# A change to a kernel

A Trainium2 kernel in raw Bass. Each change is traced through the code before it is run; then its result is given, and at the end why.

## The inputs

From the reference program:

~~~python
kernel_name = 'mk_sandwich_d1_jaxref_r2_dba93c'
_drawn_inputs = setup_inputs
def setup_inputs(seed: int=0):
    np.random.seed(seed)
    _w = jnp.asarray
    def _L0_attn_setup():
        import math
        import jax, jax.numpy as jnp
        import numpy as np
        B, S, D, H = (2, 1024, 512, 16)
        HD = D // H
        key = jax.random.key(seed)
        k1, k2, k3 = jax.random.split(key, 3)
        h = jax.random.normal(k1, (B, S, D), dtype=jnp.float32)
        Wqvk = jax.random.normal(k2, (D, 3 * D), dtype=jnp.float32) * (1.0 / math.sqrt(D))
        Wo = jax.random.normal(k3, (D, D), dtype=jnp.float32) * (1.0 / math.sqrt(D))
        return {'h': h, 'Wqvk': Wqvk, 'Wo': Wo}
    _L0_attn_in = _L0_attn_setup()
    def _L0_ffn_setup():
        import jax, jax.numpy as jnp
        import numpy as np
        B, S, D_MODEL, D_FF = (4, 1024, 512, 2048)
        def _quantum_transform(hidden, theta, w_real, w_imag):
            imag = w_imag * jnp.sin(theta + hidden * 0.1)
            quantum_phase = jnp.cos(theta) * w_real + jnp.sin(theta) * w_imag
            return hidden + quantum_phase * imag * 0.1
        key = jax.random.key(seed)
        ks = jax.random.split(key, 8)
        return {'x': jax.random.normal(ks[0], (B, S, D_MODEL), dtype=jnp.float32), 'W1': jax.random.normal(ks[1], (D_MODEL, D_FF), dtype=jnp.float32) * (1.0 / np.sqrt(D_MODEL)), 'b1': jnp.zeros((D_FF,), dtype=jnp.float32), 'quantum_phases': jax.random.normal(ks[2], (D_FF,), dtype=jnp.float32) * (2.0 * np.pi), 'quantum_weights_real': jax.random.normal(ks[3], (D_FF,), dtype=jnp.float32) * 0.1, 'quantum_weights_imag': jax.random.normal(ks[4], (D_FF,), dtype=jnp.float32) * 0.1, 'W2': jax.random.normal(ks[5], (D_FF, D_MODEL), dtype=jnp.float32) * (1.0 / np.sqrt(D_FF)), 'b2': jnp.zeros((D_MODEL,), dtype=jnp.float32)}
    _L0_ffn_in = _L0_ffn_setup()
    _d = {'L0_attn_h': _L0_attn_in['h'], 'L0_attn_Wqvk': _L0_attn_in['Wqvk'], 'L0_attn_Wo': _L0_attn_in['Wo'], 'L0_ffn_W1': _L0_ffn_in['W1'], 'L0_ffn_b1': _L0_ffn_in['b1'], 'L0_ffn_quantum_phases': _L0_ffn_in['quantum_phases'], 'L0_ffn_quantum_weights_real': _L0_ffn_in['quantum_weights_real'], 'L0_ffn_quantum_weights_imag': _L0_ffn_in['quantum_weights_imag'], 'L0_ffn_W2': _L0_ffn_in['W2'], 'L0_ffn_b2': _L0_ffn_in['b2']}
    _x0 = _d['L0_attn_h']
    _d['L0_attn_h'] = jax.random.normal(jax.random.fold_in(jax.random.key(seed), 1), (8, 1024, 512), dtype=_x0.dtype)
    del _x0
    return _d
def setup_inputs(seed=0):
    import zlib
    import numpy as np
    out = dict(_drawn_inputs(seed))
    spreads = {'L0_ffn_b1': (0.0, 0.1), 'L0_ffn_b2': (0.0, 0.1)}
    factors = {'L0_ffn_quantum_phases': 8.0,
     'L0_ffn_quantum_weights_real': 39.4,
     'L0_ffn_quantum_weights_imag': 8.0}
    for name, (base, spread) in spreads.items():
        noise = np.random.default_rng([zlib.crc32(name.encode()), seed]).standard_normal(out[name].shape)
        drawn = base * np.exp(spread * noise) if base else spread * noise
        out[name] = jnp.asarray(drawn.astype(out[name].dtype))
    for name, factor in factors.items():
        out[name] = (out[name] * factor).astype(out[name].dtype)
    return out
~~~

## The kernel

This version passes the check below. Parts that the changes do not touch are left out, as marked.

~~~python
import math
from contextlib import ExitStack
import concourse.bass as bass
from concourse import mybir
F32 = mybir.dt.float32
F32R = mybir.dt.float32r
BF16 = mybir.dt.bfloat16
F16 = mybir.dt.float16
I32 = mybir.dt.int32
ALU = mybir.AluOpType
ACT = mybir.ActivationFunctionType
AX_X = mybir.AxisListType.X
P = 128
BATCH, SEQ, D = 8, 1024, 512
HEADS, HD = 16, 32
FF = 2048
CH = 512
TPC = CH // P
KT = D // P
# ... lines 20 to 23 left out
EPS = 1e-5
# ... lines 25 to 31 left out
def split_weights(block, loads, raw, sem_loaded, sem_hi, sem_lo, after_loads=None, before_loads=None,
# ... lines 33 to 35 left out
    def _(sp):
        if before_loads:
            before_loads(sp)
        for n, (src, _at) in enumerate(loads):
            if n >= R:
                sp.wait_ge(sem_lo, n - R + 1)
            sp.dma_start(raw[n % R], src).then_inc(sem_loaded[n % R], 16)
        if after_loads:
            after_loads(sp)
    @block.scalar
    def _(act):
        for n, (_src, at) in enumerate(loads):
            act.wait_ge(sem_loaded[n % R], 16 * (n // R + 1))
            act.activation(at(0), raw[n % R], ACT.Copy).then_inc(sem_hi, 1)
        if last_scalar:
            last_scalar(act)
    @block.vector
    def _(dve):
        if first_vector:
            first_vector(dve)
        for n, (_src, at) in enumerate(loads):
            dve.wait_ge(sem_hi, n + 1)
            dve.tensor_tensor(at(1), raw[n % R], at(0).bitcast(F32), ALU.subtract).then_inc(sem_lo, 1)
def identity_matrix(pool, tile, sem):
    pool.memset(tile, 0.0).then_inc(sem, 1)
    pool.wait_ge(sem, 1)
    pool.affine_select(out=tile, in_=tile, compare_op=ALU.not_equal, fill=1.0, base=0,
                       pattern=[[-1, P]], channel_multiplier=1).then_inc(sem, 1)
def qkv_phase(nc, x, w_qvk, qk_parts, v_parts):
# ... lines 65 to 71 left out
    with ctx:
        def sb(name, shape, dt=F32):
            return ctx.enter_context(nc.sbuf_tensor(name, shape, dt))
        def sem(name):
            return ctx.enter_context(nc.semaphore("q_" + name))
        w = sb("q_w", [P, 2, KT, 3 * D], F32R)
        raw = sb("q_raw", [P, KT, 3 * D])
        xin = sb("q_x", [P, 2, TPC, D])
# ... lines 80 to 85 left out
        half = sb("q_half", [P, TPC])
        eps = sb("q_eps", [P, TPC])
        ident = sb("q_ident", [P, P])
# ... lines 89 to 92 left out
        pt = ctx.enter_context(nc.psum_tensor("q_pt", [P, 2, CH], F32))
        pm = ctx.enter_context(nc.psum_tensor("q_pm", [P, BANKS, CH], F32))
        w_loaded = [sem(f"w_loaded{n}") for n in range(KT)]
        w_hi, w_lo = sem("w_hi"), sem("w_lo")
        ident_set, half_set = sem("ident_set"), sem("half_set")
        x_loaded = [sem(f"x_loaded{e}") for e in range(2)]
        stats_done, mv_done, normed = sem("stats_done"), sem("mv_done"), sem("normed")
        ve_done, rstd_done = sem("ve_done"), sem("rstd_done")
        tr_done, tr_hi, tr_lo = sem("tr_done"), sem("tr_hi"), sem("tr_lo")
# ... lines 102 to 106 left out
        with nc.Block() as wblock:
# ... lines 108 to 114 left out
            def _(pool):
                identity_matrix(pool, ident[:, :], ident_set)
                pool.memset(half[:, :], -0.5).then_inc(half_set, 1)
                pool.memset(eps[:, :], EPS).then_inc(half_set, 1)
                pool.memset(zeros[:, :, :], 0.0).then_inc(half_set, 1)
                pool.memset(vstage[:, :, :, 0, HD:VF], 1.0).then_inc(half_set, 1)
                pool.memset(vstage[:, :, :, 1:VP, HD:VF], 0.0).then_inc(half_set, 1)
        with nc.Block() as block:
            @block.sync
            def _(sp):
                def load(n, e):
                    sp.dma_start(xin[:, e], x_v[n]).then_inc(x_loaded[e], 16)
                def store(i, e):
                    n = 2 * i + e
                    for m in range(QK):
                        sp.wait_ge(qk_lo, QK * n + m + 1 + QK)
                        sp.dma_start(qk_parts[i, m].rearrange("l p t -> p l t")[:, :, e * CH:(e + 1) * CH],
                                     stage[:, m % STAGE].bitcast(F32)).then_inc(stored[m % STAGE], 16)
                    sp.wait_ge(v_out, TPC * n + TPC + TPC)
                    sp.dma_start(v_parts[i].rearrange("(c t p) f -> c p t f", p=P, t=TPC)[e],
                                 vstage[:, :, :, :, :].rearrange("p t h a f -> p t (h a f)")).then_inc(v_stored, 16)
                for s in (*stored, v_stored):
                    sp.sem_inc(s, START)
                with sp.Fori(0, BATCH - 1) as i:
                    for e in range(2):
                        sp.wait_ge(tr_done, KT * (2 * i + e) + KT)
                        load(2 * i + e + 2, e)
                        store(i, e)
                for e in range(2):
                    store(BATCH - 1, e)
                for s in stored:
                    sp.wait_ge(s, 16 * (QK // STAGE) * NCH + START)
                sp.wait_ge(v_stored, 16 * NCH + START)
            @block.gpsimd
            def _(pool):
                def rstd_of(n, e):
                    pool.wait_ge(mv_done, n + 1)
                    pool.tensor_tensor(ve[:, e], mv[:, e, :, 1], eps[:, :], ALU.add).then_inc(ve_done, 1)
                    pool.wait_ge(ve_done, n + 1)
                    pool.tensor_tensor(rstd[:, e], ve[:, e], half[:, :], ALU.pow).then_inc(rstd_done, 1)
                def v_low_parts(n):
                    for t in range(TPC):
                        m = TPC * n + t
                        pool.wait_ge(v_rest, m + 1 + TPC)
                        pool.tensor_tensor(vstage[:, t, :, 1, 0:HD], vrest[:, t % 2], zeros[:, :, :], ALU.add
                                           ).then_inc(v_second, 1)
                        pool.wait_ge(v_second, m + 1)
                        pool.tensor_tensor(vstage[:, t, :, 2, 0:HD], vrest[:, t % 2], vstage[:, t, :, 1, 0:HD],
                                           ALU.subtract).then_inc(v_out, 1)
                rstd_of(0, 0)
                with pool.Fori(0, BATCH - 1) as i:
                    for e in range(2):
                        rstd_of(2 * i + e + 1, 1 - e)
                        v_low_parts(2 * i + e)
                rstd_of(NCH - 1, 1)
                for n in (NCH - 2, NCH - 1):
                    v_low_parts(n)
            @block.vector
            def _(dve):
                dve.sem_inc(qk_lo, QK)
                dve.sem_inc(v_rest, TPC)
                def ln_stats(n, e, turn):
                    dve.wait_ge(x_loaded[e], 16 * turn)
# ... lines 178 to 191 left out
                def transposed_lo(n, e, k):
                    dve.wait_ge(tr_hi, KT * n + k + 1)
                    dve.tensor_tensor(xT[:, e, 1, k, :], pt[:, k % 2, :], xT[:, e, 0, k, :].bitcast(F32),
                                      ALU.subtract).then_inc(tr_lo, 1)
                def chunk(i, e, last):
# ... lines 197 to 199 left out
                    for kind, m in SCHED:
# ... lines 201 to 203 left out
                        elif m < QK:
                            dve.wait_ge(qk_hi, QK * n + m + 1)
                            dve.tensor_tensor(stage[:, m % STAGE, 1], pm[:, m % BANKS, :],
                                              stage[:, m % STAGE, 0].bitcast(F32), ALU.subtract).then_inc(qk_lo, 1)
                        else:
# ... lines 209 to 211 left out
                            dve.tensor_tensor(vrest[:, t % 2], pm[:, m % BANKS, :].rearrange("p (h f) -> p h f", f=HD),
                                              vstage[:, t, :, 0, 0:HD], ALU.subtract).then_inc(v_rest, 1)
# ... lines 214 to 225 left out
            def _(act):
                act.sem_inc(v_out, TPC)
                def transposed_hi(n, e, k):
                    act.wait_ge(tr_done, KT * n + k + 1)
                    act.activation(xT[:, e, 0, k, :], pt[:, k % 2, :], ACT.Copy).then_inc(tr_hi, 1)
# ... lines 231 to 255 left out
            def _(pe):
                def transposes(n, e, k, first=False):
                    if not (first and k < 2):
                        pe.wait_ge(tr_lo, KT * n + k - 1)
# ... lines 260 to 264 left out
                def output(n, e, m):
# ... lines 266 to 272 left out
                    if m == 0:
                        pe.wait_ge(tr_lo, KT * n + KT)
# ... lines 275 to 308 left out
        for half in range(i // TPC + 1):
# ... lines 310 to 313 left out
LAG = 6
# ... lines 315 to 330 left out
        self.before, self.this, self.after = before, this, after
# ... lines 332 to 343 left out
        for m, (this, before) in enumerate(zip(*self.wo_at)):
# ... lines 345 to 378 left out
def attention_phase(nc, x, w_o, qk_parts, v_parts, x1):
# ... lines 380 to 382 left out
    PR, HR, YR = 5, 10, 4
    LIFT = 8 * math.log(2)
    ctx = ExitStack()
    with ctx:
        def sb(name, shape, dt=F32):
            return ctx.enter_context(nc.sbuf_tensor("a_" + name, shape, dt))
        def ps(name, shape):
            return ctx.enter_context(nc.psum_tensor("a_" + name, shape, F32))
        def sem(name):
            return ctx.enter_context(nc.semaphore("a_" + name))
# ... lines 393 to 400 left out
        ident = sb("ident", [P, P])
# ... lines 402 to 413 left out
        half = sb("half", [P, 1])
        eps = sb("eps", [P, 1])
# ... lines 416 to 421 left out
        w_loaded = [sem(f"w_loaded{n}") for n in range(KT)]
        w_hi, w_lo = sem("w_hi"), sem("w_lo")
        const = sem("const")
# ... lines 425 to 449 left out
        with nc.Block() as wblock:
# ... lines 451 to 463 left out
            def _(pool):
                identity_matrix(pool, ident[:, :], const)
                pool.memset(identb[:, :], 0.0).then_inc(const, 1)
                pool.memset(mask_q[:, :], 0.0).then_inc(const, 1)
                pool.memset(mask_k[:, :], 0.0).then_inc(const, 1)
                pool.wait_ge(const, 5)
                pool.affine_select(out=identb[:, :], in_=identb[:, :], compare_op=ALU.not_equal, fill=1.0, base=0,
                                   pattern=[[-1, P]], channel_multiplier=1)
                pool.affine_select(out=mask_q[:, :], in_=mask_q[:, :], compare_op=ALU.is_ge, fill=MASKED, base=0,
                                   pattern=[[-1, P]], channel_multiplier=1)
                pool.affine_select(out=mask_k[:, :], in_=mask_k[:, :], compare_op=ALU.is_ge, fill=MASKED, base=0,
                                   pattern=[[1, P]], channel_multiplier=-1)
                pool.memset(half[:, :], -0.5)
                pool.memset(eps[:, :], EPS)
                pool.memset(minus[:, :], -1.0)
                pool.memset(lift[:, :], LIFT).then_inc(const, 1)
                for b in range(2):
                    pool.wait_ge(const, 6 + b)
                    pool.memset(kp[b][KQ:KM, :, :].bitcast(F32), 1.0).then_inc(const, 1)
        with nc.Block() as block:
# ... lines 484 to 493 left out
            def _(sp):
                x1_v = x1.rearrange("b (t p) d -> b t p d", p=P)
# ... lines 496 to 499 left out
                def run(i, stage):
                    for u, k in stage.slots:
# ... lines 502 to 516 left out
                        for b, t in stage.tiles(u, k, WO_STORE):
                            sp.wait_ge(y_done, QT * (i + b) + t + 1)
                            sp.dma_start(x1_v[i + b + 2, t], y[:, t % YR, :]).then_inc(y_stored[t % YR], 16)
# ... lines 520 to 534 left out
            def _(pe):
                def piece(b, bank, m):
                    i, half_, heads, n = PIECES[m]
                    diagonal = half_ == i // TPC
                    for s, h in enumerate(heads):
                        last = pe.matmul(pw[:, bank, s * n:(s + 1) * n], qp[b][0:KQ, h, i * P:(i + 1) * P],
                                         kp[b][0:KQ, h, half_ * CH:half_ * CH + n], start=True, stop=not diagonal)
                        if diagonal:
                            last = pe.matmul(pw[:, bank, (s + 1) * n - P:(s + 1) * n], identb[:, :], mask_q[:, :],
                                             start=False, stop=True)
                    return last
# ... lines 546 to 589 left out
                def weigh(i, u, k, t):
                    c, j = STEPS[k]
                    b, v = u % 2, UNITS * i + u
                    first = first_query(k) // P
# ... lines 594 to 627 left out
            def _(act):
                def exponentials(i, u, k):
                    v, off = UNITS * i + u, first_query(k)
                    wait(act, lo_done, NS * v + k - PR + 1)
                    act.wait_ge(st_done, NS * v + k + 1)
                    act.activation(prob[:, k % PR, :, off:QC], pst[:, k % 2, :, off:QC], ACT.Exp, scale=SCALE,
                                   bias=lift[:, :]).then_inc(exp_done, 1)
                def high(i, u, k):
                    v, off = UNITS * i + u, first_query(k)
                    act.wait_ge(exp_done, NS * v + k + 1)
                    wait(act, pv_done, NS * v + k - HR + 1)
                    act.activation(prob_hi[:, k % HR, :, off:QC], prob[:, k % PR, :, off:QC], ACT.Copy
                                   ).then_inc(hi_done, 1)
                def wo_norm(i, t):
                    act.wait_ge(small_done, 4 * (QT * i + t) + 4)
                    act.activation(y[:, t % YR, :], y[:, t % YR, :], ACT.Identity, bias=small[:, t % YR, 3:4],
                                   scale=small[:, t % YR, 1:2]).then_inc(y_norm, 1)
                def run(i, stage):
                    for u, k in stage.slots:
                        if stage.this:
                            exponentials(i, u, k)
                        e = stage.earlier(u, k, 1)
                        if e:
                            high(i, *e)
                        for b, t in stage.tiles(u, k, WO_NORM):
                            wo_norm(i + b, t)
                run_all(act, run)
            @block.vector
            def _(dve):
                def maxima(i, at, before, what, unit, m, bank):
                    dve.wait_ge(work_done, before + at + 1)
                    if what == "piece":
# ... lines 660 to 662 left out
                        dve.tensor_reduce(out, src, AX_X, ALU.max).then_inc(released, 1)
# ... lines 664 to 667 left out
                    else:
# ... lines 669 to 671 left out
                        dve.tensor_scalar(nm[:, 0, :], src, -1.0, None, ALU.mult).then_inc(nm_hi, 1)
                        dve.wait_ge(nm_hi, v + 1)
                        dve.scalar_tensor_tensor(nm[:, 1, :], src, -1.0, nm[:, 0, :].bitcast(F32), ALU.mult,
                                                 ALU.subtract).then_inc(released, 1)
                def sums(i, u, c, t):
# ... lines 677 to 679 left out
                    dve.tensor_reduce(osum[:, t], acc[:, t, 0:HPG * VH].rearrange("p (h a f) -> p h f a", a=VP, f=VF),
                                      AX_X, ALU.add).then_inc(acc_read, 1)
                def normalise(i, u, c):
                    n = NC * (UNITS * i + u) + c
                    dve.wait_ge(acc_read, TQ * (n + 1))
                    dve.reciprocal(rden[:, :, :], osum[:, :, :, HD]).then_inc(rden_done, 1)
# ... lines 686 to 689 left out
                def turned(i, u, c, at, before, bank):
# ... lines 691 to 694 left out
                    dve.tensor_tensor(oT[:, 1, u % UNITS, cols], pw[:, bank, 0:QC],
                                      oT[:, 0, u % UNITS, cols].bitcast(F32), ALU.subtract).then_inc(released, 1)
# ... lines 697 to 732 left out
            def _(pool):
                def low(i, u, k):
                    v, off = UNITS * i + u, first_query(k)
                    pool.wait_ge(hi_done, NS * v + k + 1)
                    pool.tensor_tensor(prob_lo[:, k % HR, :, off:QC], prob[:, k % PR, :, off:QC],
                                       prob_hi[:, k % HR, :, off:QC], ALU.subtract).then_inc(lo_done, 1)
                def wo_small(i, t):
# ... lines 740 to 742 left out
                    pool.tensor_tensor(small[:, s, 0:1], mv[:, s, 1:2], eps[:, :], ALU.add).then_inc(small_done, 1)
                    pool.wait_ge(small_done, c + 1)
                    pool.tensor_tensor(small[:, s, 1:2], small[:, s, 0:1], half[:, :], ALU.pow).then_inc(small_done, 1)
# ... lines 746 to 751 left out
                def wo_add(i, t):
# ... lines 753 to 755 left out
                    pool.tensor_tensor(y[:, s, :], y[:, s, :], xr[:, t % 2, :], ALU.add).then_inc(y_done, 1)
# ... lines 757 to 766 left out
def ffn_phase(nc, x1, w1, b1, phases, w_real, w_imag, w2, b2, out):
    TWO_PI = 2 * math.pi
    TURN = 6.283185
    PI_IN = 3.1415925
    SLOPE = 0.1
    ROUND = 1.5 * 2 ** 23
    C1 = 201 / 32
    C2 = round((TWO_PI - C1) * 2 ** 20) / 2 ** 20
    C3 = TWO_PI - C1 - C2
    NF = FF // P
    HB = 3
    AR = 2
    XS = 32.0
    ROOM = 1 / 256
# ... lines 781 to 786 stand in the diff
    ctx = ExitStack()
    with ctx:
        def sb(name, shape, dt=F32):
            return ctx.enter_context(nc.sbuf_tensor("f_" + name, shape, dt))
        def sem(name):
            return ctx.enter_context(nc.semaphore("f_" + name))
        w1s = sb("w1", [P, 2, KT, FF], F16)
        w2s = sb("w2", [P, 2, NF, D], F16)
        raw = sb("raw", [P, 8, FF])
        xT = sb("xT", [P, 2, 2, KT, CH], F16)
        xin = sb("x", [P, 2, TPC, D])
        work = sb("work", [P, TPC, D])
        act_r = sb("act", [P, AR, 2, CH], F16)
        hidden_work = sb("hidden_work", [P, 4, CH])
        arg = hidden_work[:, 0:2]
# ... lines 802 to 808 stand in the diff
        coef = sb("coef", [P, NF])
# ... lines 810 to 817 stand in the diff
        stats = sb("stats", [P, 2, TPC, 6])
        seen = sb("seen", [P, 1])
        mv = sb("mv", [P, 2, TPC, 2])
        ve = sb("ve", [P, 2, TPC])
        rstd = sb("rstd", [P, 2, TPC])
        half = sb("half", [P, TPC])
        eps = sb("eps", [P, 2, TPC])
        ph = ctx.enter_context(nc.psum_tensor("f_ph", [P, HB, CH], F32))
        pt = ctx.enter_context(nc.psum_tensor("f_pt", [P, CH], F32))
        py = ctx.enter_context(nc.psum_tensor("f_py", [P, TPC, D], F32))
        w_loaded = [sem(f"w_loaded{n}") for n in range(8)]
        w_hi, w_lo = sem("w_hi"), sem("w_lo")
        const, vec_loaded, b2_loaded = sem("const"), sem("vec_loaded"), sem("b2_loaded")
        vec_turned, vec_step, trig = sem("vec_turned"), sem("vec_step"), sem("trig")
        top_turned, top_spread = sem("top_turned"), sem("top_spread")
        x_loaded = [sem(f"x_loaded{e}") for e in range(2)]
        stats_done, mv_done, ve_done, rstd_done = sem("stats_done"), sem("mv_done"), sem("ve_done"), sem("rstd_done")
        normed, tr_done, tr_hi, tr_lo = sem("normed"), sem("tr_done"), sem("tr_hi"), sem("tr_lo")
# ... lines 836 to 840 left out
        x1_v = x1[2:BATCH + 2].rearrange("b (c t p) d -> (b c) p t d", p=P, t=TPC)
        out_v = out.rearrange("b (c t p) d -> (b c) p t d", p=P, t=TPC)
        b2_rows = b2.rearrange("(o d) -> o d", o=1).broadcast_to([P, D])
        def bank_of(f):
            return f % HB if f < NF - 1 else 1
        def freed_at(n, f):
            back = {0: -3, 1: 0, 2: -1, NF - 1: NF - 2}.get(f, f - HB + 1)
            return (max(NF * n + back, 0) if isinstance(n, int) else NF * n + back) + START
        def piece(n, part):
# ... lines 850 to 954 stand in the diff
                def load(n, e):
                    sp.dma_start(xin[:, e], x1_v[n]).then_inc(x_loaded[e], 16)
                def finish(n):
# ... lines 958 to 963 stand in the diff
                        finish(2 * i + e)
                        load(2 * i + e + 2, e)
                for e in range(2):
                    finish(2 * (BATCH - 1) + e)
                sp.wait_ge(y_stored, 16 * NCH + START)
            @block.gpsimd
            def _(pool):
                def rstd_of(number, which):
                    pool.wait_ge(mv_done, number + 1)
# ... lines 973 to 978 stand in the diff
                    rstd_of(2 * n, 0)
                    rstd_of(2 * n + 1, 1)
                rstd_of(2 * NCH - 2, 0)
                rstd_of(2 * NCH - 1, 0)
            @block.vector
            def _(dve):
                def statistics(number, which, src):
                    for t in range(TPC):
                        last = dve.bn_stats(stats[:, which, t, :], src[:, t, :])
                    last.then_inc(stats_done, 1)
                    dve.wait_ge(stats_done, number + 1)
                    dve.tensor_copy(seen[:, :], stats[:, which, 0, 0:1])
                    for t in range(TPC):
                        last = dve.bn_aggr(mv[:, which, t, :], stats[:, which, t, :])
                    last.then_inc(mv_done, 1)
                def scale(number, which, dst, src, done):
                    dve.wait_ge(rstd_done, number + 1)
                    for t in range(TPC):
                        last = dve.tensor_scalar(dst[:, t, :], src[:, t, :], mv[:, which, t, 0:1],
                                                 rstd[:, which, t:t + 1], ALU.subtract, ALU.mult)
                    last.then_inc(done, 1)
                def transposed_lo(n, e, k):
                    dve.wait_ge(tr_hi, KT * n + k + 1)
                    dve.scalar_tensor_tensor(xT[:, e, 1, k, :], pt[:, :], XS, xT[:, e, 0, k, :], ALU.mult, ALU.subtract
                                             ).then_inc(tr_lo, 1)
                def post_read(n):
                    dve.wait_ge(tr_done, KT * min(n + 2, NCH) if isinstance(n, int) else KT * (n + 2))
                    for t in range(TPC):
                        dve.wait_ge(w2_done, TPC * n + t + 1 + START)
                        dve.tensor_tensor(work[:, t, :], py[:, t, :], b2s[:, :], ALU.add).then_inc(y_read, 1)
# ... lines 1009 to 1011 left out
                def post_residual(n, e, number):
                    scale(number, 0, work, work, y_normed)
                    dve.wait_ge(y_normed, n + 1)
                    dve.tensor_tensor(work[:, :, :], work[:, :, :], xin[:, e], ALU.add).then_inc(y_final, 1)
                def activate_lo(F, s, r):
                    dve.wait_ge(act_hi, F + 1)
                    dve.tensor_tensor(act_r[:, r, 1, :], arg[:, s, :], act_r[:, r, 0, :], ALU.subtract
                                      ).then_inc(act_lo, 1)
                def chunk(i, e, first, last):
                    n = 2 * i + e
                    number = 2 * n
                    for f in range(NF):
                        F = NF * n + f
                        s = f % 2
                        if f == READ_AT and not first:
                            post_read(n - 1)
                        dve.wait_ge(arg_done, F + 1)
                        dve.tensor_scalar(whole[:, s, :], arg[:, s, :], ROUND, -ROUND, ALU.add, ALU.add
                                          ).then_inc(whole_done, 1)
                        dve.wait_ge(whole_done, F + 1)
                        dve.tensor_tensor(whole[:, s, :], arg[:, s, :], whole[:, s, :], ALU.subtract
# ... lines 1033 to 1038 stand in the diff
                        if f == POST_AT[0] and not first:
                            post_stats(n - 1, number)
                        if f == POST_AT[1] and not first:
                            post_residual(n - 1, 1 - e, number)
                        if f == STATS_AT and not last:
                            dve.wait_ge(x_loaded[1 - e], 16 * (i + 1 + e))
                            statistics(number + 1, 1, xin[:, 1 - e])
                        if f == APPLY_AT and not last:
                            if not first:
                                dve.wait_ge(y_stored, 16 * n + START)
# ... lines 1049 to 1061 stand in the diff
                    for e in range(2):
                        chunk(i, e, False, False)
                for e in range(2):
                    chunk(BATCH - 1, e, False, e == 1)
                activate_lo(NF * NCH - 1, (NF - 1) % 2, (NF - 1) % AR)
# ... lines 1067 to 1071 left out
            def _(act):
                def transposed_hi(n, e, k):
                    act.wait_ge(tr_done, KT * n + k + 1)
                    act.activation(xT[:, e, 0, k, :], pt[:, :], ACT.Identity, scale=XS).then_inc(tr_hi, 1)
                def activate(n, f, F, s, r):
                    act.wait_ge(q_done, F + 1 + START)
                    act.activation(arg[:, s, :], whole[:, s, :], ACT.Relu, bias=vec[:, 0, f:f + 1]
                                   ).then_inc(relu_done, 1)
                    if f >= AR:
                        act.wait_ge(w2_used, (NF - 1) * n + f - AR + 1)
                    elif f == 0:
                        act.wait_ge(w2_used, (NF - 1) * n)
# ... lines 1084 to 1087 left out
                def chunk(i, e, first, last):
                    n = 2 * i + e
                    for f in range(NF):
                        F = NF * n + f
                        s = f % 2
                        act.wait_ge(h_done, F + 1)
                        if f >= 2 or not first:
                            act.wait_ge(act_lo, F - 1 + START)
                        act.activation(arg[:, s, :], ph[:, bank_of(f), :], ACT.Identity, bias=turn0[:, f:f + 1],
                                       scale=fold[:, 0:1]).then_inc(arg_done, 1)
                        if f >= 1:
                            activate(n, f - 1, F - 1, 1 - s, (f - 1) % AR)
                        elif not first:
                            activate(n - 1, NF - 1, F - 1, 1 - s, (NF - 1) % AR)
                        act.wait_ge(frac_done, F + 1)
# ... lines 1103 to 1110 stand in the diff
                    for e in range(2):
                        chunk(i, e, False, False)
                for e in range(2):
                    chunk(BATCH - 1, e, False, e == 1)
                activate(NCH - 1, NF - 1, NF * NCH - 1, (NF - 1) % 2, (NF - 1) % AR)
            @block.tensor
            def _(pe):
                def transposes(n, e, k, first=False):
                    if not (first and k == 0):
                        pe.wait_ge(tr_lo, KT * n + k)
                    if k == 0:
                        pe.wait_ge(normed, n + 1)
                    for t in range(TPC):
                        last = pe.transpose(pt[:, t * P:(t + 1) * P], work[:, t, k * P:(k + 1) * P], ident[:, :])
                    last.then_inc(tr_done, 1)
                def hidden(n, e, f):
                    pe.wait_ge(q_done, freed_at(n, f))
                    if f == 0:
                        pe.wait_ge(tr_lo, KT * n + KT)
# ... lines 1130 to 1134 left out
                def output(n, f):
                    pe.wait_ge(act_lo, NF * n + f + 1 + START)
                    if f == 0:
                        pe.wait_ge(y_read, TPC * n + START)
                    for t in range(TPC):
                        for j, (a, b) in enumerate(PASSES):
                            last = pe.matmul(py[:, t, :], act_r[:, f % AR, b, t * P:(t + 1) * P], w2s[:, a, f, :],
                                             start=(f == 0 and j == 0), stop=(f == NF - 1 and j == len(PASSES) - 1))
                        if f == NF - 1:
                            last.then_inc(w2_done, 1)
                    if f < NF - 1:
                        last.then_inc(w2_used, 1)
                def chunk(i, e, first, last):
                    n = 2 * i + e
                    for f in range(NF):
                        hidden(n, e, f)
# ... lines 1151 to 1163 stand in the diff
                    for e in range(2):
                        chunk(i, e, False, False)
                for e in range(2):
                    chunk(BATCH - 1, e, False, e == 1)
                for f in range(NF - LAG, NF):
                    output(NCH - 1, f)
def layer(nc, x, w_qvk, w_o, w1, b1, phases, w_real, w_imag, w2, b2, out):
    qk_parts = nc.dram_tensor("qk_parts", [BATCH, 2 * GROUPS, 2, P, SEQ], F32, kind="Internal").ap()
    v_parts = nc.dram_tensor("v_parts", [BATCH, SEQ, VROW], BF16, kind="Internal").ap()
    x1 = nc.dram_tensor("x1", [BATCH + 2, SEQ, D], F32, kind="Internal").ap()
    qkv_phase(nc, x, w_qvk, qk_parts, v_parts)
    attention_phase(nc, x, w_o, qk_parts, v_parts, x1)
    ffn_phase(nc, x1, w1, b1, phases, w_real, w_imag, w2, b2, out)
# ... lines 1177 to 1197 left out
~~~

## The check

Each version is built for the chip and then run in the instruction-level simulator with its race detector on. The run must end, and the outputs must be finite and agree with the reference within bounds. A version can fail by a data race, a semaphore race, a deadlock, NaN or inf, wrong values, a read of memory that it has not written, or a refusal by the build. The simulator fills memory that was never written with NaN and refuses most reads of bytes that still belong to an earlier tile. The race detector takes semaphore waits and drains, with what follows from them, as order. Queue order serves between TensorE's matmuls and transposes, except in the row-tile case below; on another engine it does not order a compute instruction's write after an earlier compute instruction's read, whatever the distance. It also counts as data races, when nothing orders them, two engines on one PSUM bank and 32-partition quadrant, reads included; two matmuls from different row tiles of one tiling mode into one bank and quadrant; and two Pool instructions in which different Q7 cores both read or both write the same 16 partitions, the cores being counted from each operand's start partition. A wait on an engine's compute instruction covers its earlier compute instructions. Most reads of SBUF or PSUM bytes last written under another tensor's name are refused, padding included.

## Change 1, to the kernel above

~~~diff
--- before.py
+++ after.py
@@ -781,6 +781,8 @@
     EXPONENT = 0x7F800000
     TINY = 2.0 ** -60
     LAG = 2
+    TOP = (23, 39)
+    SCALED = (28, 44)
     READ_AT, POST_AT = 2, (3, 5)
     STATS_AT, APPLY_AT = 7, 9
     TR_AT = {11: 0, 12: 1, 13: 2, 14: 3}
@@ -802,7 +804,7 @@
         whole = hidden_work[:, 2:4]
         b2s = sb("b2", [P, D])
         ident = sb("ident", [P, P])
-        ones = sb("ones", [2, P])
+        ones = sb("ones", [1, P])
         vec_rows = sb("vec_rows", [4 * NF, P])
         vec = sb("vec", [P, 4, NF])
         tmp = sb("tmp", [P, 12, NF])
@@ -810,8 +812,7 @@
         turn0 = sb("turn0", [P, NF])
         amax = sb("amax", [P, 2, 6])
         top = sb("top", [P, 2])
-        top_row = sb("top_row", [2, 1])
-        top_diag = sb("top_diag", [2, 2])
+        top_row = sb("top_row", [1, 2])
         pow2 = sb("pow2", [P, 2])
         scale_w = sb("scale_w", [P, 2])
         fold = sb("fold", [P, 4])
@@ -850,105 +851,6 @@
             if n < KT:
                 return w1s[:, part, n, :]
             return w2s[:, part, 4 * (n - KT):4 * (n - KT) + 4, :].rearrange("p k d -> p (k d)")
-        with nc.Block() as wblock:
-            @wblock.sync
-            def _(sp):
-                for n, v in enumerate((b1, phases, w_real, w_imag)):
-                    sp.dma_start(vec_rows[n * NF:(n + 1) * NF, :], v.rearrange("(f p) -> f p", p=P)
-                                 ).then_inc(vec_loaded, 16)
-                for n in range(KT):
-                    sp.dma_start(raw[:, n, :], w1[n * P:(n + 1) * P, :]).then_inc(w_loaded[n], 16)
-                for g in range(NF // 4):
-                    sp.dma_start(raw[:, KT + g, :].rearrange("p (k d) -> p k d", k=4),
-                                 w2.rearrange("(g k p) d -> g p k d", k=4, p=P)[g]).then_inc(w_loaded[KT + g], 16)
-                sp.dma_start(xin[:, 0], x1_v[0]).then_inc(x_loaded[0], 16)
-                sp.dma_start(b2s[:, :], b2_rows).then_inc(b2_loaded, 16)
-            @wblock.vector
-            def _(dve):
-                steps = [0]
-                def then(ins):
-                    steps[0] += 1
-                    ins.then_inc(vec_step, 1)
-                    dve.wait_ge(vec_step, steps[0])
-                bias, th, wr, wi = (vec[:, n, :] for n in range(4))
-                turns, thr, sin_a, cos_a, over, sin_t, cos_t = (tmp[:, n, :] for n in range(7))
-                dve.wait_ge(const, 5)
-                dve.wait_ge(vec_turned, 1)
-                then(dve.tensor_copy(vec[:, :, :].rearrange("p v f -> p (v f)"), pt[:, 0:4 * NF]))
-                then(dve.tensor_scalar(turns, th, 1 / TWO_PI, ROUND, ALU.mult, ALU.add))
-                then(dve.tensor_scalar(turns, turns, -ROUND, None, ALU.add))
-                then(dve.scalar_tensor_tensor(thr, turns, -C1, th, ALU.mult, ALU.add))
-                then(dve.scalar_tensor_tensor(thr, turns, -C2, thr, ALU.mult, ALU.add))
-                then(dve.scalar_tensor_tensor(thr, turns, -C3, thr, ALU.mult, ALU.add))
-                then(dve.tensor_scalar(sin_a, thr, PI_IN, -PI_IN, ALU.min, ALU.max))
-                then(dve.tensor_scalar(cos_a, thr, math.pi / 2, None, ALU.add))
-                then(dve.tensor_scalar(over, cos_a, PI_IN, -TWO_PI, ALU.is_gt, ALU.mult))
-                then(dve.tensor_tensor(cos_a, cos_a, over, ALU.add))
-                then(dve.tensor_scalar(cos_a, cos_a, PI_IN, -PI_IN, ALU.min, ALU.max))
-                then(dve.scalar_tensor_tensor(turn0[:, :], bias, SLOPE, thr, ALU.mult, ALU.add))
-                then(dve.tensor_scalar(turn0[:, :], turn0[:, :], 1 / TWO_PI, None, ALU.mult))
-                dve.wait_ge(trig, 2)
-                then(dve.tensor_tensor(cos_t, cos_t, wr, ALU.mult))
-                then(dve.tensor_tensor(sin_t, sin_t, wi, ALU.mult))
-                then(dve.tensor_tensor(cos_t, cos_t, sin_t, ALU.add))
-                then(dve.tensor_tensor(cos_t, cos_t, wi, ALU.mult))
-                then(dve.tensor_scalar(coef[:, :], cos_t, SLOPE, None, ALU.mult))
-                dve.tensor_reduce(fold[:, 0:1], coef[:, :], AX_X, ALU.max, apply_absolute_value=True)
-                then(dve.tensor_reduce(fold[:, 1:2], bias, AX_X, ALU.max, apply_absolute_value=True))
-                then(dve.tensor_scalar(amax[:, 0, 4:6], fold[:, 0:2], ROOM, None, ALU.mult))
-                then(dve.memset(amax[:, 1, 4:6], 0.0))
-                for n in range(8):
-                    dve.wait_ge(w_loaded[n], 16)
-                    last = dve.tensor_reduce(amax[:, n // KT, n % KT:n % KT + 1], raw[:, n, :], AX_X, ALU.max,
-                                             apply_absolute_value=True)
-                then(last)
-                then(dve.tensor_reduce(top[:, :], amax[:, :, :], AX_X, ALU.max))
-                dve.wait_ge(top_turned, 1)
-                then(dve.tensor_reduce(top_row[:, :], pt[0:2, 0:P], AX_X, ALU.max))
-                then(dve.tensor_scalar(top_diag[:, :], ident[0:2, 0:2], top_row[:, 0:1], None, ALU.mult))
-                dve.wait_ge(top_spread, 1)
-                then(dve.tensor_copy(pow2[:, :], pt[:, 0:2]))
-                then(dve.tensor_scalar(pow2[:, :].bitcast(I32), pow2[:, :].bitcast(I32), EXPONENT, None,
-                                       ALU.bitwise_and))
-                then(dve.tensor_scalar(pow2[:, :], pow2[:, :], 2.0, TINY, ALU.mult, ALU.max))
-                then(dve.reciprocal(scale_w[:, :], pow2[:, :]))
-                then(dve.tensor_scalar(fold[:, 0:1], pow2[:, 0:1], SLOPE / TWO_PI / XS, None, ALU.mult))
-                then(dve.tensor_scalar(fold[:, 1:2], scale_w[:, 0:1], XS, None, ALU.mult))
-                then(dve.tensor_tensor(fold[:, 2:3], fold[:, 1:2], scale_w[:, 1:2], ALU.mult))
-                then(dve.tensor_tensor(fold[:, 3:4], fold[:, 2:3], fold[:, 2:3], ALU.mult))
-                then(dve.tensor_scalar(coef[:, :], coef[:, :], fold[:, 1:2], None, ALU.mult))
-                then(dve.tensor_scalar(bias, bias, fold[:, 1:2], None, ALU.mult))
-                then(dve.tensor_scalar(eps[:, 0, :], eps[:, 0, :], fold[:, 3:4], None, ALU.mult))
-                dve.wait_ge(b2_loaded, 16)
-                then(dve.tensor_scalar(b2s[:, :], b2s[:, :], fold[:, 2:3], None, ALU.mult))
-                for n in range(8):
-                    dve.wait_ge(w_hi, n + 1)
-                    dve.scalar_tensor_tensor(piece(n, 1), raw[:, n, :], scale_w[:, n // KT:n // KT + 1], piece(n, 0),
-                                             ALU.mult, ALU.subtract).then_inc(w_lo, 1)
-            @wblock.scalar
-            def _(act):
-                act.wait_ge(vec_step, 11)
-                act.activation(tmp[:, 5, :], tmp[:, 2, :], ACT.Sin).then_inc(trig, 1)
-                act.activation(tmp[:, 6, :], tmp[:, 3, :], ACT.Sin).then_inc(trig, 1)
-                act.wait_ge(vec_step, 29)
-                for n in range(8):
-                    act.activation(piece(n, 0), raw[:, n, :], ACT.Identity, scale=scale_w[:, n // KT:n // KT + 1]
-                                   ).then_inc(w_hi, 1)
-            @wblock.tensor
-            def _(pe):
-                pe.wait_ge(vec_loaded, 64)
-                pe.wait_ge(const, 5)
-                pe.transpose(pt[:, 0:4 * NF], vec_rows[:, :], ident[0:4 * NF, 0:4 * NF]).then_inc(vec_turned, 1)
-                pe.wait_ge(vec_step, 23)
-                pe.transpose(pt[0:2, 0:P], top[:, :], ident[:, :]).then_inc(top_turned, 1)
-                pe.wait_ge(vec_step, 25)
-                pe.matmul(pt[:, 0:2], ones[:, :], top_diag[:, :], start=True, stop=True).then_inc(top_spread, 1)
-            @wblock.gpsimd
-            def _(pool):
-                identity_matrix(pool, ident[:, :], const)
-                pool.memset(half[:, :], -0.5).then_inc(const, 1)
-                pool.memset(eps[:, :, :], EPS).then_inc(const, 1)
-                pool.memset(ones[:, :], 1.0).then_inc(const, 1)
         with nc.Block() as block:
             @block.sync
             def _(sp):
@@ -958,6 +860,16 @@
                     sp.wait_ge(y_final, n + 1)
                     sp.dma_start(out_v[n], work[:, :, :]).then_inc(y_stored, 16)
                 sp.sem_inc(y_stored, START)
+                for n, v in enumerate((b1, phases, w_real, w_imag)):
+                    sp.dma_start(vec_rows[n * NF:(n + 1) * NF, :], v.rearrange("(f p) -> f p", p=P)
+                                 ).then_inc(vec_loaded, 16)
+                for n in range(KT):
+                    sp.dma_start(raw[:, n, :], w1[n * P:(n + 1) * P, :]).then_inc(w_loaded[n], 16)
+                load(0, 0)
+                for g in range(NF // 4):
+                    sp.dma_start(raw[:, KT + g, :].rearrange("p (k d) -> p k d", k=4),
+                                 w2.rearrange("(g k p) d -> g p k d", k=4, p=P)[g]).then_inc(w_loaded[KT + g], 16)
+                sp.dma_start(b2s[:, :], b2_rows).then_inc(b2_loaded, 16)
                 load(1, 1)
                 with sp.Fori(0, BATCH - 1) as i:
                     for e in range(2):
@@ -973,6 +885,11 @@
                     pool.tensor_tensor(ve[:, which], mv[:, which, :, 1], eps[:, which, :], ALU.add).then_inc(ve_done, 1)
                     pool.wait_ge(ve_done, number + 1)
                     pool.tensor_tensor(rstd[:, which], ve[:, which], half[:, :], ALU.pow).then_inc(rstd_done, 1)
+                identity_matrix(pool, ident[:, :], const)
+                pool.memset(half[:, :], -0.5).then_inc(const, 1)
+                pool.memset(eps[:, :, :], EPS).then_inc(const, 1)
+                pool.memset(ones[:, :], 1.0).then_inc(const, 1)
+                pool.wait_ge(const, 5)
                 rstd_of(0, 1)
                 rstd_of(1, 1)
                 with pool.Fori(1, NCH - 1) as n:
@@ -1033,6 +950,8 @@
                                           ).then_inc(frac_done, 1)
                         if f >= 1 or not first:
                             activate_lo(F - 1, 1 - s, (f - 1) % AR)
+                        if first and f < KT:
+                            weight_lo(KT + f)
                         dve.wait_ge(sin_done, F + 1)
                         dve.scalar_tensor_tensor(whole[:, s, :], arg[:, s, :], coef[:, f:f + 1], ph[:, bank_of(f), :],
                                                  ALU.mult, ALU.add).then_inc(q_done, 1)
@@ -1049,13 +968,82 @@
                             scale(number + 1, 1, work, xin[:, 1 - e], normed)
                         if f in TR_AT and not last:
                             transposed_lo(n + 1, 1 - e, TR_AT[f])
+                steps = [0]
+                def then(ins):
+                    steps[0] += 1
+                    ins.then_inc(vec_step, 1)
+                    dve.wait_ge(vec_step, steps[0])
+                def power_of_two(which):
+                    then(dve.tensor_reduce(top[:, which:which + 1], amax[:, which, :], AX_X, ALU.max))
+                    dve.wait_ge(top_turned, which + 1)
+                    then(dve.tensor_reduce(top_row[:, which:which + 1], pt[0:1, 0:P], AX_X, ALU.max))
+                    dve.wait_ge(top_spread, which + 1)
+                    p2 = pow2[:, which:which + 1]
+                    then(dve.tensor_copy(p2, pt[:, 0:1]))
+                    then(dve.tensor_scalar(p2.bitcast(I32), p2.bitcast(I32), EXPONENT, None, ALU.bitwise_and))
+                    then(dve.tensor_scalar(p2, p2, 2.0, TINY, ALU.mult, ALU.max))
+                    then(dve.reciprocal(scale_w[:, which:which + 1], p2))
+                def largest(n):
+                    dve.wait_ge(w_loaded[n], 16)
+                    return dve.tensor_reduce(amax[:, n // KT, n % KT:n % KT + 1], raw[:, n, :], AX_X, ALU.max,
+                                             apply_absolute_value=True)
+                def weight_lo(n):
+                    dve.wait_ge(w_hi, n + 1)
+                    dve.scalar_tensor_tensor(piece(n, 1), raw[:, n, :], scale_w[:, n // KT:n // KT + 1], piece(n, 0),
+                                             ALU.mult, ALU.subtract).then_inc(w_lo, 1)
+                bias, th, wr, wi = (vec[:, n, :] for n in range(4))
+                turns, thr, sin_a, cos_a, over, sin_t, cos_t = (tmp[:, n, :] for n in range(7))
                 for s in (q_done, y_read, act_lo):
                     dve.sem_inc(s, START)
+                dve.wait_ge(const, 5)
+                dve.wait_ge(vec_turned, 1)
+                then(dve.tensor_copy(vec[:, :, :].rearrange("p v f -> p (v f)"), pt[:, 0:4 * NF]))
+                then(dve.tensor_scalar(turns, th, 1 / TWO_PI, ROUND, ALU.mult, ALU.add))
+                then(dve.tensor_scalar(turns, turns, -ROUND, None, ALU.add))
+                then(dve.scalar_tensor_tensor(thr, turns, -C1, th, ALU.mult, ALU.add))
+                then(dve.scalar_tensor_tensor(thr, turns, -C2, thr, ALU.mult, ALU.add))
+                then(dve.scalar_tensor_tensor(thr, turns, -C3, thr, ALU.mult, ALU.add))
+                then(dve.tensor_scalar(sin_a, thr, PI_IN, -PI_IN, ALU.min, ALU.max))
+                then(dve.tensor_scalar(cos_a, thr, math.pi / 2, None, ALU.add))
+                then(dve.tensor_scalar(over, cos_a, PI_IN, -TWO_PI, ALU.is_gt, ALU.mult))
+                then(dve.tensor_tensor(cos_a, cos_a, over, ALU.add))
+                then(dve.tensor_scalar(cos_a, cos_a, PI_IN, -PI_IN, ALU.min, ALU.max))
+                then(dve.scalar_tensor_tensor(turn0[:, :], bias, SLOPE, thr, ALU.mult, ALU.add))
+                then(dve.tensor_scalar(turn0[:, :], turn0[:, :], 1 / TWO_PI, None, ALU.mult))
+                dve.wait_ge(trig, 2)
+                then(dve.tensor_tensor(cos_t, cos_t, wr, ALU.mult))
+                then(dve.tensor_tensor(sin_t, sin_t, wi, ALU.mult))
+                then(dve.tensor_tensor(cos_t, cos_t, sin_t, ALU.add))
+                then(dve.tensor_tensor(cos_t, cos_t, wi, ALU.mult))
+                then(dve.tensor_scalar(coef[:, :], cos_t, SLOPE, None, ALU.mult))
+                dve.tensor_reduce(fold[:, 0:1], coef[:, :], AX_X, ALU.max, apply_absolute_value=True)
+                then(dve.tensor_reduce(fold[:, 1:2], bias, AX_X, ALU.max, apply_absolute_value=True))
+                then(dve.tensor_scalar(amax[:, 0, KT:KT + 2], fold[:, 0:2], ROOM, None, ALU.mult))
+                then(dve.memset(amax[:, 1, KT:KT + 2], 0.0))
+                for n in range(KT):
+                    last = largest(n)
+                then(last)
+                power_of_two(0)
+                then(dve.tensor_scalar(fold[:, 0:1], pow2[:, 0:1], SLOPE / TWO_PI / XS, None, ALU.mult))
+                then(dve.tensor_scalar(fold[:, 1:2], scale_w[:, 0:1], XS, None, ALU.mult))
+                then(dve.tensor_scalar(coef[:, :], coef[:, :], fold[:, 1:2], None, ALU.mult))
+                then(dve.tensor_scalar(bias, bias, fold[:, 1:2], None, ALU.mult))
                 dve.wait_ge(x_loaded[0], 16)
                 statistics(0, 1, xin[:, 0])
                 scale(0, 1, work, xin[:, 0], normed)
+                for n in range(KT):
+                    weight_lo(n)
                 for k in range(KT):
                     transposed_lo(0, 0, k)
+                for n in range(KT, 2 * KT):
+                    last = largest(n)
+                then(last)
+                power_of_two(1)
+                then(dve.tensor_tensor(fold[:, 2:3], fold[:, 1:2], scale_w[:, 1:2], ALU.mult))
+                then(dve.tensor_tensor(fold[:, 3:4], fold[:, 2:3], fold[:, 2:3], ALU.mult))
+                then(dve.tensor_scalar(eps[:, 0, :], eps[:, 0, :], fold[:, 3:4], None, ALU.mult))
+                dve.wait_ge(b2_loaded, 16)
+                then(dve.tensor_scalar(b2s[:, :], b2s[:, :], fold[:, 2:3], None, ALU.mult))
                 chunk(0, 0, True, False)
                 chunk(0, 1, False, False)
                 with dve.Fori(1, BATCH - 1) as i:
@@ -1103,8 +1091,20 @@
                         act.activation(arg[:, s, :], whole[:, s, :], ACT.Sin, scale=TURN).then_inc(sin_done, 1)
                         if f in TR_AT and not last:
                             transposed_hi(n + 1, 1 - e, TR_AT[f])
+                def weight_hi(n):
+                    act.activation(piece(n, 0), raw[:, n, :], ACT.Identity, scale=scale_w[:, n // KT:n // KT + 1]
+                                   ).then_inc(w_hi, 1)
+                act.wait_ge(vec_step, 11)
+                act.activation(tmp[:, 5, :], tmp[:, 2, :], ACT.Sin).then_inc(trig, 1)
+                act.activation(tmp[:, 6, :], tmp[:, 3, :], ACT.Sin).then_inc(trig, 1)
+                act.wait_ge(vec_step, SCALED[0])
+                for n in range(KT):
+                    weight_hi(n)
                 for k in range(KT):
                     transposed_hi(0, 0, k)
+                act.wait_ge(vec_step, SCALED[1])
+                for n in range(KT, 2 * KT):
+                    weight_hi(n)
                 chunk(0, 0, True, False)
                 chunk(0, 1, False, False)
                 with act.Fori(1, BATCH - 1) as i:
@@ -1151,13 +1151,27 @@
                         if f in TR_AT and not last:
                             transposes(n + 1, 1 - e, TR_AT[f])
                         if f >= LAG:
+                            if first and f - LAG < KT:
+                                pe.wait_ge(w_lo, KT + f - LAG + 1)
                             output(n, f - LAG)
                         elif not first:
                             output(n - 1, NF + f - LAG)
+                def spread(which):
+                    pe.wait_ge(vec_step, TOP[which])
+                    pe.transpose(pt[0:1, 0:P], top[:, which:which + 1], ident[:, :]).then_inc(top_turned, 1)
+                    pe.wait_ge(vec_step, TOP[which] + 1)
+                    pe.matmul(pt[:, 0:2], ones[:, :], top_row[:, which:which + 1].to_broadcast([1, 2]), start=True,
+                              stop=True).then_inc(top_spread, 1)
                 pe.sem_inc(w2_done, START)
-                pe.wait_ge(w_lo, 8)
+                pe.wait_ge(vec_loaded, 64)
+                pe.wait_ge(const, 5)
+                pe.transpose(pt[:, 0:4 * NF], vec_rows[:, :], ident[0:4 * NF, 0:4 * NF]).then_inc(vec_turned, 1)
+                spread(0)
                 for k in range(KT):
                     transposes(0, 0, k, first=True)
+                pe.wait_ge(tr_lo, KT)
+                spread(1)
+                pe.wait_ge(w_lo, KT)
                 chunk(0, 0, True, False)
                 chunk(0, 1, False, False)
                 with pe.Fori(1, BATCH - 1) as i:
~~~

### Trace

1. The diff, in order.
 - New constants `TOP = (23, 39)` and `SCALED = (28, 44)`, thresholds on `vec_step`.
 - `ones` becomes [1, P], `top_row` becomes [1, 2], and `top_diag` goes.
 - The whole `wblock` goes: loads, constants, weight scaling and splitting.
 - SP: the same loads now open the main block, with `load(0, 0)` after the w1 loads.
 - Pool: the identity and the memsets move in front of `rstd_of(0, 1)`, with a wait `const >= 5`.
 - DVE: `chunk` gains `weight_lo(KT + f)` for the first chunk. The prologue is rebuilt around `then`, `power_of_two`, `largest` and `weight_lo`.
 - ACT: two Sins, `weight_hi` 0 to 3, four `transposed_hi`, then `weight_hi` 4 to 7 behind `SCALED[1]`.
 - PE: vector transpose, `spread(0)`, four transposes, `spread(1)`, then `w_lo` waits in the chunk.

2. Loads and constants. w1 goes to `raw[:, 0..3]` on `w_loaded[0..3]` and w2 to `raw[:, 4..7]` on `w_loaded[4..7]`. Each semaphore takes 16 once, and `largest(n)` waits 16. `load(0, 0)` puts 16 on `x_loaded[0]`, and DVE waits 16 before `statistics(0, 1, xin[:, 0])`. Pool reaches `const` 5 by 2 increments for the identity plus 3 memsets. DVE and PE both wait for 5 before using `ident`, `ones` or `eps`. These writers precede their readers.

3. Shapes of the spread. `pe.transpose(pt[0:1, 0:P], top[:, which:which + 1], ident)` turns a [128, 1] column into one row of PSUM. DVE reads `pt[0:1, 0:P]`, exactly what was written, and writes `top_row[0:1, which]`. The matmul contracts one partition: `ones` [1, 128] against `top_row` broadcast to [1, 2], giving `pt[:, 0:2]`. The copy reads `pt[:, 0:1]`. PE takes both operands from SBUF and writes PSUM, which the Trainium skill's PSUM page permits.

4. Is `pt` raced between the vector transpose and `spread(0)`? The transpose raises `vec_turned`; DVE's copy of `pt[:, 0:4 * NF]` is step 1. PE then waits `vec_step >= TOP[0]`, which is 23 and so covers step 1. The question becomes whether 23 is the step that writes `top`.

5. `vec_step` is counted by hand, one increment per `then`, with DVE waiting for each.
 - 1: copy to `vec`.
 - 2, 3: `turns`.
 - 4, 5, 6: `thr`.
 - 7: `sin_a`. 8: `cos_a`. 9: `over`. 10, 11: `cos_a`.
 - 12, 13: `turn0`.
 - 14 to 17: the products after `trig >= 2`. 18: `coef`.
 - The reduction into `fold[:, 0:1]` is outside `then`; 19: `fold[:, 1:2]`.
 - 20: `amax[:, 0, KT:KT + 2]`. 21: memset of `amax[:, 1, KT:KT + 2]`.
 - 22: `then(last)` after `largest` 0 to 3.
 - 23: `top[:, 0:1]` in `power_of_two(0)`.
 So `TOP[0] = 23` is right. ACT's wait for 11 also matches the last write of `cos_a`.

6. The rest of `power_of_two(0)`: PE transposes at 23 and raises `top_turned` to 1; DVE reduces to `top_row`, step 24. PE waits `TOP[0] + 1 = 24`, runs the matmul, and raises `top_spread` to 1. DVE then does 25 copy, 26 mask, 27 doubling, 28 reciprocal. `SCALED[0] = 28` agrees, so ACT's `weight_hi(0..3)` sees a finished `scale_w[:, 0:1]`.

7. The middle of the prologue adds four: 29 `fold[:, 0:1]`, 30 `fold[:, 1:2]`, 31 `coef`, 32 `bias`. `statistics` and `scale` increment `stats_done`, `mv_done` and `normed` only. `weight_lo` increments `w_lo`, and `transposed_lo` increments `tr_lo`. None passes through `then`. `rstd_of(0, 1)` on Pool answers `mv_done` 1, so `normed` reaches 1 and PE's first transposes proceed. ACT does `weight_hi(0..3)` and then the four `transposed_hi`; DVE does the four `weight_lo` and then the four `transposed_lo`. PE's transpose k waits `tr_lo >= k`, so the chain advances to `tr_lo = 4`.

8. Does the first transpose overwrite `pt` too early? It waits `normed >= 1`, issued by DVE after step 25's read of `pt` had been waited on. That closes it.

9. Second half on DVE: `largest(4..7)` and `then(last)` is step 33. `power_of_two(1)` starts with `top[:, 1:2]`, step 34, and then `dve.wait_ge(top_turned, 2)`. Does PE supply it? PE passes `pe.wait_ge(tr_lo, KT)` at 4 and enters `spread(1)`: `pe.wait_ge(vec_step, TOP[which])` with `TOP[1] = 39`. The counter stands at 34. The second `top_turned` increment comes only from the transpose behind that wait, and the next `vec_step` increment is `top_row`, behind DVE's wait. Each waits for the other.

10. Could something else lift `vec_step` by 5? In the printed lines it is incremented only inside `then`, which only DVE's prologue calls. The left-out bodies inside functions, such as `post_stats`, run within later chunks that DVE has not reached. ACT is meanwhile stopped at `vec_step >= 44`.

11. Cross-check of the numbers: with 34 as the top step, the reciprocal would be 39, followed by 40 and 41 for `fold`, 42 for `eps` and 43 for `b2s`. The whole prologue issues 43 steps, so `SCALED[1] = 44` is also beyond any value reached. Both second entries are five too high: 39 is the reciprocal's step, not that of `top`.

12. Remaining places. `weight_lo(KT + f)` in the first chunk pairs with PE's `w_lo >= KT + f - LAG + 1`: output 0 waits 5, and DVE supplies it at f = 1 (`first and f < KT`, with f = 0 giving piece 4). That is consistent, but never reached. The `amax` column layout stays six wide.

13. Weighing: no ordering fault was found in the lines that run before the stop. The stop at `vec_step` 34 does not depend on timing: DVE needs `top_turned` 2, PE needs `vec_step` 39. The forecast is a hang.

Verdict before the run: it deadlocks (chance of passing: 2 in 100).

### Result

The version deadlocked.

~~~text
DeadlockException: Deadlock detected!
simulate(): machine quiescent with 22 timeline(s) still parked — deadlock:
  core 0 I-16411: parked on SemWait { wait: SyncWait { sync_type: semaphore, id: 189, ant_name: Some("f_mv_done"), wait_mode: sem_ge_imm, wait_value: Some(2), wait_reg: None }, receive_overhead_ns: 35 }
  core 0 I-16569: parked on SemWait { wait: SyncWait { sync_type: semaphore, id: 184, ant_name: Some("f_top_turned"), wait_mode: sem_ge_imm, wait_value: Some(2), wait_reg: None }, receive_overhead_ns: 7 }
  core 0 I-17814: parked on SemWait { wait: SyncWait { sync_type: semaphore, id: 182, ant_name: Some("f_vec_step"), wait_mode: sem_ge_imm, wait_value: Some(44), wait_reg: None }, receive_overhead_ns: 8 }
[cut]
~~~

## Trying a fix

Steps 9 and 11 found it. `f_top_turned` waiting for 2 is DVE in `power_of_two(1)`, and `f_vec_step` waiting for 44 is ACT at `SCALED[1]`; PE's wait for 39 is in the cut part. Both second entries, 39 and 44, must be five lower.

~~~diff
--- before.py
+++ after.py
@@ -782,6 +782,6 @@
     TINY = 2.0 ** -60
     LAG = 2
-    TOP = (23, 39)
-    SCALED = (28, 44)
+    TOP = (23, 34)
+    SCALED = (28, 39)
     READ_AT, POST_AT = 2, (3, 5)
     STATS_AT, APPLY_AT = 7, 9
~~~

With 34, PE transposes the finished `top[:, 1:2]`; 35 then covers `top_row`, and 39 covers the reciprocal that writes `scale_w[:, 1:2]`. The wait `tr_lo >= KT` already protects `pt` from early reuse. The risk is a fault in the first chunk that the hang hid, but `weight_lo` reaches 5 to 8 just as PE's `w_lo` waits require. The left-out lines carry the remaining doubt, so a pass is likely. Chance of passing: 93 in 100.

The patched version passed the check.

The run confirms that with 34 and 39 the prologue completes and that the first chunk hid no second fault under this check; the patched version was not run on a chip. The patch cures the fault. It adds no order beyond what the data need and gives up no part of the change. The two entries were changed together, so no run shows either alone. The try's "must be five lower" holds for 39 but is too strict for 44: by the count, DVE issues steps 40 to 43 without an answer from ACT, so any value from 39 to 43 would let ACT go on with `scale_w[:, 1:2]` finished.

## Why change 1 failed

The rule comes from the code: each `then` adds one to `vec_step`, and `dve.wait_ge(vec_step, steps[0])` holds DVE until it has. A literal threshold on another engine must therefore be no earlier than the step of its producer, and no later than the last step that DVE can issue without the answer that stands behind that wait. Before the change, `wblock` had one pass, whose literals 23, 25 and 29 matched `top`, `top_diag` and the reciprocal.

A chip would hang as well: the Trainium skill's page on debugging hangs names unsatisfiable semaphore waits as a cause.

The trace in hindsight. The forecast was right. Step 9 decided it, with step 5's count and step 11's cross-check.

Step 12 is false in "DVE supplies it at f = 1". The prologue's four `weight_lo` calls leave `w_lo` at 4, and `weight_lo(KT + f)` at f = 0 raises it to 5, which is what output 0 waits for.

Step 10 leaned on left-out bodies such as `post_stats`; the run bore it out, since nothing in them lifted `vec_step` to 39. Step 11's second fault, 44 above the last count of 43, would have stopped ACT even with `TOP[1]` right. In the patched version that entry is 39.

To carry over. When a prologue step counter feeds waits on other engines through literal thresholds, count every `then` up to each producing step, and check that the counter can reach each threshold before its engine waits for what stands behind that threshold. Comparing with the final count alone would catch 44 but not 39.
